# Gated per-id expert layer, then a top-2 expert feed-forward layer

A Trainium2 kernel in raw Bass, and a series of changes to it. Each change is traced through the code, then its result is given.

The kernel sorts token rows by the expert that their ids name into `TILES` tiles of 128 rows, and Pool gathers each tile into a slot of `x_ring` and later scatters it to `x1_rows`. For each tile, Vector computes the row statistics, Pool raises the variance plus `EPS` to the power -0.5, Vector normalises into `h`, and Tensor transposes and multiplies by context matrices that are held as high and low parts, with Scalar applying Silu between the two products. A second phase runs batch by batch: a gate chooses two experts, SP loads their weights, and Tensor, Scalar and Vector run the split-precision feed-forward layer and add the residual. Every engine has its own instruction stream, and only counting semaphores such as `ones_made`, `h_ready`, `hT_done` and `y_taken` order one engine against another.

## The inputs

The reference program's inputs, by name, type and shape:

~~~text
x: float32 [4, 512, 512]
itok_BxS_13_99985: int32 [4, 512]
ctx_2048: float32 [4, 512, 512]
g_xattn: float32 [1]
g_ffn: float32 [1]
L0_ffn_gate_W: float32 [6, 512]
L0_ffn_W1: float32 [6, 512, 352]
L0_ffn_b1: float32 [6, 352]
L0_ffn_W2: float32 [6, 352, 512]
L0_ffn_b2: float32 [6, 512]
~~~

## The kernel

This version passes the check below. Parts that the changes do not touch are left out, as marked.

~~~python
from contextlib import ExitStack
import math
import concourse.bass as bass
from concourse import mybir
FP32 = mybir.dt.float32
FP32R = mybir.dt.float32r
BF16 = mybir.dt.bfloat16
FP16 = mybir.dt.float16
I32 = mybir.dt.int32
U32 = mybir.dt.uint32
ALU = mybir.AluOpType
ACT = mybir.ActivationFunctionType
AX_X = mybir.AxisListType.X
P = 128
EPS = 1e-5
VOCAB = 25000
def at_least(engine, sem, value):
    if not (isinstance(value, int) and value <= 0):
        engine.wait_ge(sem, value)
def wait_apart(engine, sem, value, counted):
    engine.wait_ge(sem, value)
    if not isinstance(value, int):
        engine.sem_inc(counted, 1)
class Chain:
    def __init__(self, engine, sem, counted):
        self.engine, self.sem, self.counted, self.at = engine, sem, counted, 0
    def sign(self, ins):
        self.at = self.at + 1
        ins.then_inc(self.sem, 1)
        return self.at
    def wait(self, count, apart=False):
        if apart:
            wait_apart(self.engine, self.sem, count, self.counted)
        else:
            self.engine.wait_ge(self.sem, count)
    def run(self, ins, apart=False):
        self.wait(self.sign(ins), apart)
def flamingo_kernel(nc, x, ids, ctx, g_xattn, g_ffn, gate_w, w1, b1, w2, b2, out):
    B, S, D = x.shape
    E = ctx.shape[0]
    F1 = ctx.shape[1]
    NE, _, F2 = w1.shape
    N = B * S
    KD = D // P
    DS = D + 2
    KF1 = F1 // P
    IDC = N // P
    FIRST_BY_POOL = 3
    FAR = 1024.0
    AFTER_ROWS = E - 1
    WARM = (7, 10)
    TILES = N // P + E - 1
    RING = 6
    LOOPED = (TILES - RING + 1) // RING * RING
    AHEAD = 4
    TT = S // P
    EARLY = TT + E - 1
    PREP = TILES - 7
    LATER = TILES - E
    BY_ACT = (0, 1)
    BY_DVE = tuple(n for n in range(E * KD) if n not in BY_ACT)
    FC = -(-F2 // P)
    MA = F2 - (FC - 1) * P
    MB = P - MA
    LW = F2 - MB - (FC - 1) * P
    TABLES = KD + 2 * FC + 1
    ORDER = (tuple(range(FC)), (0, FC - 1, 1))
    REST = (FC - 1) * P
    W1N = KD * P + KD * REST
    WN = W1N + FC * D
    PARTS = [slice(0, KD * P), slice(KD * P, W1N), slice(W1N, WN)]
    EXPERT_IDS = VOCAB // E
    assert N <= 2048 and AHEAD == E and E + 1 == RING - 1
    assert EARLY < RING + 2 and TILES - 7 > EARLY + 2 and F1 == D and MA % 32 == 0 and FC == 3 and 2 * LW == P and B >= 2
    x_rows = x.rearrange("b s d -> (b s) d")
    x1_rows = nc.dram_tensor("x1_scratch", [N + TILES * P, DS], FP32, kind="Internal").ap()
    with ExitStack() as stack:
        def sb(name, shape, dt=FP32):
            return stack.enter_context(nc.sbuf_tensor(name, shape, dt))
        def sem(name):
            return stack.enter_context(nc.semaphore(name))
        banks = [stack.enter_context(nc.psum_tensor(f"bank{i}", [P, 512], FP32)) for i in range(8)]
# ... lines 83 to 99 left out
        CTX = E * KD * F1 * 4
        FIRST = [TT * D * 4, 2 * S * 4, KD * S * 4, KD * S * 4, X1B * 4]
        region = (nc.sbuf_base + 31) // 32 * 32
        sb("region", [P, (2 * CTX + sum(FIRST)) // 4])
        def at(name, shape, dt, offset):
            return nc.alloc_sbuf_tensor_at(name, shape, dt, offset=region + offset)
# ... lines 106 to 117 left out
        def hT_of(j):
            return (hT1_hi, hT1_lo) if j == 1 else (hT_hi, hT_lo)
        def hT_bank(j):
            return aT_ps if j == 1 else hT_ps
        def z_bank(j):
            return y_ps if j == 0 else z_ps
        x1_odd = at("x1_odd", [P, X1B], FP32, (2 * KD + FC) * S * 4)
        def x1_of(b, start, size):
            return (x1_odd if b % 2 else x1_even)[:, start:start + size]
        def mix_bank(b):
            return t_ps[1] if b else o_ps[0]
        def rest_of(tensor, start, stop):
            return tensor[:, PARTS[1]].rearrange("p (k f) -> p k f", k=KD)[:, :, start:stop]
# ... lines 131 to 153 left out
        used = [IDC * 2 * TILES // 2]
        def table(*shape):
            start = used[0]
            used[0] = start + math.prod(shape)
            assert used[0] <= WN - D
            flat = w_raw[0][:, start:used[0]]
            if len(shape) == 1:
                return flat
            return flat.rearrange("p (a b) -> p a b", b=shape[1])
        col_i = table(P).bitcast(I32)
        col = sb("col", [P, P])
        part_i = sb("part_i", [P, 1], I32)
        part = sb("part", [P, 1])
        below = sb("below", [P, P], BF16)
        early = sb("early", [P, P], BF16)
        ones_h = sb("ones_h", [P, P], BF16)
        half = sb("half", [P, 1])
        slot_i = sb("slot_i", [P, TILES], I32)
        slot = sb("slot", [P, TILES])
        ids_i = sb("ids_i", [P, IDC], I32)
        ids_f = sb("ids_f", [P, IDC])
        least = table(E + 1, IDC)
        member = table(E, IDC)
        scan0 = sb("scan0", [P, 1 + E * IDC])
# ... lines 178 to 196 left out
        DIGITS = 2
        tile_hot = w_raw[0][:, 0:IDC * DIGITS * LATER // 2].bitcast(FP16).rearrange("p (c g j) -> p c g j", g=DIGITS, j=LATER)
        slot_hot = w_raw[1][:, 0:IDC * P // 2].bitcast(FP16).rearrange("p (c s) -> p c s", s=P)
        FIRST_AT = IDC * P // 2
# ... lines 201 to 265 left out
        hi_done = [sem(f"hi_done{s}") for s in range(2)]
        lo_done = [sem(f"lo_done{s}") for s in range(2)]
        hid_done, gelu_done, a2_ready = sem("hid_done"), sem("gelu_done"), sem("a2_ready")
        pair_done, o_done, o_taken, out_stored = sem("pair_done"), sem("o_done"), sem("o_taken"), sem("out_stored")
        pads_made, waited = sem("pads_made"), sem("waited")
        b1_padded, masks_made = sem("b1_padded"), sem("masks_made")
        half_copied, folded = sem("half_copied"), sem("folded")
        tiles_landed, warmed = sem("tiles_landed"), sem("warmed")
        ctx_rest_done, ctx_lo_by_act = sem("ctx_rest_done"), sem("ctx_lo_by_act")
        block = stack.enter_context(nc.Block())
        W1_REST_DMAS, W2_DMAS = (2, 1), (3, 9)
        def b1_of(s, c, rows, e):
            place = (KD + s * FC + c) * NE
            return tables[rows, place:place + NE][:, bass.ds(e, 1)]
        primed = (o_taken, out_stored, gelu_done, a2_ready)
        def wait_primed(engine, sem, value):
            engine.wait_ge(sem, value + 1)
# ... lines 283 to 288 left out
        def _(sp):
# ... lines 290 to 300 left out
            def load_experts(b):
# ... lines 302 to 306 left out
                def w1_cols(e, start, stop):
                    return w1[bass.ds(e, 1), :, start:stop].rearrange("o (k p) f -> p (o k) f", p=P)
                def w2_rows(e, start, stop):
                    return w2[bass.ds(e, 1), start:stop].rearrange("o f d -> (o f) d")
                def w2_blocks(e, start):
                    return w2[bass.ds(e, 1), start:start + full].rearrange("o (c p) d -> p (o c) d", p=P)
                last = slice(W1N + (FC - 1) * D, WN)
                blocks = [raw[:, W1N:W1N + (FC - 1) * D].rearrange("p (c d) -> p c d", d=D) for raw in w_raw]
                if b > 0:
                    sp.wait_ge(lo_done[0], len(PARTS) * b)
                sp.dma_start(part_of(first, 0), w1_cols(one, 0, P)).then_inc(w1_here[0], 16)
                sp.dma_start(rest_of(first, 0, P + MA), w1_cols(one, P, F2)).then_inc(w1_rest_here[0], 16)
# ... lines 319 to 322 left out
                if b > 0:
                    sp.wait_ge(lo_done[1], len(PARTS) * b)
                sp.dma_start(part_of(second, 0), w1_cols(two, MB, MB + P)).then_inc(w1_here[1], 16)
                sp.dma_start(rest_of(second, 0, P + LW), w1_cols(two, MB + P, F2)).then_inc(w1_rest_here[1], 16)
# ... lines 327 to 337 left out
            sp.wait_ge(ctxT_done, E * KD)
            sp.wait_ge(tiles_landed, EARLY)
            load_x1(0)
            sp.wait_ge(rows_done, 1)
            sp.wait_ge(pads_made, 2)
            load_experts(0)
            sp.wait_ge(tiles_landed, TILES)
            for b in range(0, B - 1):
                wait_apart(sp, h2_ready, TT * b + TT, waited)
# ... lines 347 to 351 left out
            wait_primed(sp, out_stored, 16 * TT * B)
        @block.gpsimd
        def _(pool):
            pool.iota(col_i[:, :], [[1, P]], base=0, channel_multiplier=0).then_inc(iota_made, 1)
            pool.iota(part_i[:, :], [[0, 1]], base=0, channel_multiplier=1).then_inc(iota_made, 1)
            pool.iota(slot_i[:, :], [[P, TILES]], base=N, channel_multiplier=1).then_inc(iota_made, 1)
            pool.iota(token_i[:, :], [[1, IDC]], base=0, channel_multiplier=IDC).then_inc(token_made, 1)
            pool.memset(half[:, :], -0.5).then_inc(pool_step, 1)
            pool.wait_ge(pool_step, 1)
            chain = Chain(pool, pool_step, waited)
            chain.at = 1
            pool.memset(b1_rows[:, 0:MA], 0.0).then_inc(b1_padded, 1)
            pool.memset(b1_rows[:, MA + F2:4 * P], 0.0).then_inc(b1_padded, 1)
# ... lines 365 to 370 left out
            pool.wait_ge(masks_made, 6)
            pool.tensor_tensor(bias_mask[:, 0:2], bias_mask[:, 0:2], bias_mix[:, 0:2], ALU.add).then_inc(masks_made, 1)
            pool.wait_ge(pslot_done, 1)
            for c in range(FIRST_BY_POOL):
                pool.tensor_scalar(slot_hot[:, c, :], col_h[:, :], pslot[:, c:c + 1], None, ALU.is_equal).then_inc(slot_hot_done, 1)
            def gather(j, r):
                pool.indirect_dma_start(x_ring[:, r * DS:r * DS + D], None, x_rows,
                                        bass.IndirectOffsetOnAxis(get_rows[:, j:j + 1], 0)).then_inc(gathered[r], 16)
            def inverse_root(j):
                pool.wait_ge(ve_ready, j + 1)
                pool.tensor_tensor(rstd1[:, :], ve1[:, :], half[:, 0:1],
                                   ALU.pow).then_inc(rstd_ready, 1)
            def scatter(j, r):
                pool.wait_ge(x1_ready, j + 1)
                deviation = x_ring[:, (r + 1) * DS - 1:(r + 1) * DS]
                chain.run(pool.tensor_tensor(deviation, deviation, half[:, 0:1], ALU.pow), apart=True)
                pool.indirect_dma_start(x1_rows, bass.IndirectOffsetOnAxis(put_rows[:, j:j + 1], 0),
                                        x_ring[:, r * DS:(r + 1) * DS], None).then_inc(scattered[r], 16)
            def landed(j):
                pool.wait_ge(scattered[j % RING], 16 * (j // RING) + 16)
                pool.sem_inc(tiles_landed, 1)
            pool.wait_ge(first_routed, 2)
# ... lines 393 to 397 left out
            def by_expert(values):
                return values.unsqueeze(2).to_broadcast([P, E, IDC])
# ... lines 400 to 412 left out
            run(pool.tensor_tensor(ahead[:, :], jump[:, 0, :], jump[:, 1, :], ALU.add))
            pool.tensor_tensor(ptile[:, :], own_tile[:, :], ahead[:, :], ALU.add).then_inc(ptile_made, 1)
            inverse_root(E - 1)
            pool.wait_ge(routed, 2)
            gather(E, E)
            scatter(0, 0)
            inverse_root(AHEAD)
            gather(RING - 1, RING - 1)
            for k in range(0, LOOPED // RING):
                for r in range(1, RING + 1):
                    j = k * RING + r
                    scatter(j, r % RING)
                    inverse_root(j + AHEAD)
                    pool.wait_ge(scattered[r - 1], 16 * k + 16)
                    pool.sem_inc(tiles_landed, 1)
                    gather(j + RING - 1, r - 1)
            for j in range(LOOPED + 1, TILES):
                scatter(j, j % RING)
                landed(j - 1)
                if j + RING - 1 < TILES:
                    gather(j + RING - 1, (j - 1) % RING)
                if j + AHEAD < TILES:
                    inverse_root(j + AHEAD)
            landed(TILES - 1)
        @block.vector
        def _(dve):
            chain = Chain(dve, dve_step, waited)
            run = chain.run
            dve.memset(ones_h[:, :], 1.0).then_inc(ones_made, 1)
            dve.memset(ones[:, :], 1.0).then_inc(ones_made, 1)
            dve.wait_ge(iota_made, 3)
            dve.tensor_copy(part[:, :], part_i[:, :]).then_inc(part_made, 1)
            run(dve.tensor_copy(col[:, :], col_i[:, :]))
            dve.wait_ge(part_made, 1)
            dve.tensor_scalar(ident[:, :], col[:, :], part[:, 0:1], None, ALU.is_equal).then_inc(consts_made, 1)
            dve.tensor_scalar(below[:, :], col[:, :], part[:, 0:1], None, ALU.is_gt).then_inc(consts_made, 1)
            dve.tensor_scalar(neg_ident[:, :], col[:, :], part[:, 0:1], -1.0, ALU.is_equal, ALU.mult).then_inc(consts_made, 1)
            dve.wait_ge(ones_made, 2)
            dve.tensor_scalar(early[:, :], ones[:, :], part[:, 0:1], float(S // IDC), ALU.mult, ALU.is_lt).then_inc(consts_made, 1)
            dve.tensor_copy(col_h[:, :], col[:, :]).then_inc(tables_made, 1)
            dve.memset(eps_row[:, 0:1], 0.0).then_inc(tables_made, 1)
# ... lines 454 to 466 left out
            with nc.allow_low_precision(reason="counts up to the number of columns are exact in bfloat16"):
                dve.tensor_reduce(rowcnt[:, :], member[:, :, :], AX_X, ALU.add).then_inc(rowcnt_done, 1)
            flat = member[:, :, :].rearrange("p e c -> p (e c)")
            run(dve.tensor_tensor_scan(scan0[:, 1:1 + E * IDC], ones[:, 0:E * IDC], flat, 0.0, ALU.mult, ALU.add))
# ... lines 471 to 473 left out
            SHIFT = P.bit_length() - 1
            def by_expert(values):
                return values.unsqueeze(2).to_broadcast([P, E, IDC])
# ... lines 477 to 505 left out
            run(dve.tensor_tensor(ntile[:, E:2 * E], ntile[:, E:2 * E], ntile[:, 0:E], ALU.subtract))
            dve.tensor_tensor_scan(ends[:, :], ones[:, 0:2 * E], ntile[:, :], float(E), ALU.mult, ALU.add).then_inc(ext_made, 1)
            def rows_of(place, bank, size, signal):
                run(dve.scalar_tensor_tensor(unused[:, place], bank[:, size:2 * size], 1.0, slot[:, place], ALU.subtract, ALU.mult))
                run(dve.tensor_tensor(rows_f[:, place], bank[:, 0:size], unused[:, place], ALU.subtract))
                dve.tensor_scalar(get_rows[:, place], rows_f[:, place], float(N - 1), None, ALU.min).then_inc(signal, 1)
                dve.tensor_copy(put_rows[:, place], rows_f[:, place]).then_inc(signal, 1)
            dve.wait_ge(first_rows_done, 1)
            rows_of(slice(0, E), aT_ps, E, first_routed)
            def ring_row(j, start, size):
                return x_ring[:, bass.ds((j % RING) * DS + start, size)]
            def rows_statistics(j):
                dve.wait_ge(gathered[j % RING], 16 * (j // RING) + 16)
                run(dve.bn_stats(stats1[:, :], ring_row(j, 0, D)), apart=True)
                run(dve.bn_aggr(mv1[:, :], stats1[:, :]))
                dve.tensor_scalar(ve1[:, :], mv1[:, 1:2], EPS, None, ALU.add).then_inc(ve_ready, 1)
            def residual(j, bank=y_ps):
                dve.wait_ge(y_done, j + 1)
                place = ring_row(j, 0, D)
                dve.scalar_tensor_tensor(place, bank[:, :], tg[:, 0:1], place, ALU.mult, ALU.add).then_inc(y_taken, 1)
                wait_apart(dve, y_taken, j + 1, waited)
                run(dve.bn_stats(stats2[:, :], ring_row(j, 0, D)), apart=True)
                run(dve.bn_aggr(mv2[:, :], stats2[:, :]))
                dve.tensor_tensor(ring_row(j, D, 2), mv2[:, :], eps_row[:, :], ALU.add).then_inc(x1_ready, 1)
            def normalise(j):
                dve.wait_ge(rstd_ready, j + 1)
                at_least(dve, hT_done, j)
                dve.tensor_scalar(h[:, :], ring_row(j, 0, D), mv1[:, 0:1], rstd1[:, :],
                                  ALU.subtract, ALU.mult).then_inc(h_ready, 1)
            def h_low(j):
                dve.wait_ge(hT_hi_done, j + 1)
                hi, lo = hT_of(j)
                dve.tensor_tensor(lo[:, :, :].rearrange("p k t -> p (k t)"), hT_bank(j)[:, :],
                                  hi[:, :, :].rearrange("p k t -> p (k t)").bitcast(FP32),
                                  ALU.subtract).then_inc(hT_lo_done, 1)
            def a_low(j, bank=aT_ps, hi=aT_hi, lo=aT_lo):
                dve.wait_ge(aT_hi_done, j + 1)
                dve.tensor_tensor(lo[:, :, :].rearrange("p k t -> p (k t)"), bank[:, :],
                                  hi[:, :, :].rearrange("p k t -> p (k t)").bitcast(FP32),
                                  ALU.subtract).then_inc(aT_lo_done, 1)
            def up(j):
                dve.wait_ge(silu_done, j + 1)
                dve.tensor_tensor(a[:, :], z_bank(j)[:, :], a[:, :], ALU.mult).then_inc(a_ready, 1)
            def ctx_low(n):
                dve.wait_ge(ctx_hi_done, n + 1)
                dve.tensor_tensor(ctx_lo[:, n * F1:(n + 1) * F1], o_ps[n % 4][:, :],
                                  ctx_hi[:, n * F1:(n + 1) * F1].bitcast(FP32), ALU.subtract).then_inc(ctx_lo_done, 1)
# ... lines 553 to 558 left out
            ctx_low(9)
            dve.wait_ge(tg_done, 1)
            h_low(0)
            normalise(1)
# ... lines 563 to 587 left out
            chain.wait(ended_by)
            dve.scalar_tensor_tensor(te_i[:, :], ended[:, :, E - 1], -float(E), te[:, :], ALU.mult, ALU.add).then_inc(te_made, 1)
            residual(0)
            ctx_low(14)
            dve.wait_ge(rows_done, 1)
            rows_of(slice(E, TILES), o_ps[0], LATER, routed)
            ctx_low(15)
            for j in range(2, PREP):
                a_low(j - 1)
                if j > 2:
                    normalise(j + 1)
                    residual(j - 2)
                h_low(j + 1)
                up(j)
                rows_statistics(j + 2)
            def ffn_normalise(b, ts=range(TT)):
                at_least(dve, h2T_done, KD * b)
                for t in ts:
                    dve.wait_ge(x1_here[t], 16 * b + 16)
                    dve.tensor_scalar(h2[:, t * D:(t + 1) * D], x1_of(b, t * DS, D), x1_of(b, t * DS + D, 1),
                                      x1_of(b, t * DS + D + 1, 1), ALU.subtract, ALU.mult).then_inc(h2_ready, 1)
# ... lines 609 to 614 left out
            def scale_logits(b):
                dve.wait_ge(logit_done, b + 1)
                run(dve.tensor_scalar(logit[:, :], t_ps[0][0:1, 0:NE], 1.0 / S, None, ALU.mult))
                dve.tensor_reduce(neg_max[:, :], logit[:, :], AX_X, ALU.max, negate=True).then_inc(neg_max_ready, 1)
            def choose(b):
                dve.wait_ge(expo_done, b + 1)
# ... lines 621 to 624 left out
            def mixing(b):
                run(dve.tensor_tensor(tsum[:, :], top[:, 0:1], top[:, 1:2], ALU.add))
                run(dve.reciprocal(tinv[:, :], tsum[:, :]))
                run(dve.tensor_scalar(mix1[:, 0:2], top[:, 0:2], tinv[:, 0:1], tg[0:1, 1:2], ALU.mult, ALU.mult))
                run(dve.tensor_copy(mix1[:, 2:4].bitcast(FP32R), mix1[:, 0:2]))
                dve.tensor_tensor(mix1[:, 4:6], mix1[:, 0:2], mix1[:, 2:4], ALU.subtract).then_inc(mix1_ready, 1)
            def spread_mix(b):
                dve.wait_ge(mix_spread, b + 1)
                spread, at = mix_bank(b), (b % 2) * 3
                dve.tensor_copy(mix[:, at:at + 2], spread[:, 0:2])
                dve.tensor_copy(mix[0:MA, at + 2:at + 3], spread[0:MA, 0:1])
                dve.tensor_copy(mix[MA:P, at + 2:at + 3], spread[MA:P, 1:2])
                run(dve.tensor_tensor(bias_mix[LW:P, :], spread[LW:P, 2:6], bias_mask[LW:P, :], ALU.mult))
                dve.tensor_reduce(bias_of[LW:P, b % 2:b % 2 + 1], bias_mix[LW:P, :], AX_X, ALU.add).then_inc(mix_ready, 1)
            def split_low(b, s, piece):
                dve.wait_ge(hi_done[s], len(PARTS) * b + piece + 1)
                raw, hi, lo = w_raw[s], w_hi[s], w_lo[s]
                if s == 0 or piece == 0:
                    dve.tensor_tensor(part_of(lo, piece), part_of(raw, piece), part_of(hi, piece).bitcast(FP32),
                                      ALU.subtract).then_inc(lo_done[s], 1)
                elif piece == 1:
                    dve.tensor_tensor(rest_of(hi, P + LW, REST), rest_of(raw, P, P + LW), rest_of(hi, P, P + LW).bitcast(FP32),
                                      ALU.subtract)
                    dve.tensor_tensor(rest_of(lo, 0, P), rest_of(raw, 0, P), rest_of(hi, 0, P).bitcast(FP32),
                                      ALU.subtract).then_inc(lo_done[s], 1)
                else:
                    dve.tensor_tensor(lo[:, W1N:WN - D], raw[:, W1N:WN - D], hi[:, W1N:WN - D].bitcast(FP32),
                                      ALU.subtract).then_inc(lo_done[s], 1)
            def split_low_last(b):
                dve.wait_ge(hi_done[1], len(PARTS) * (b + 1))
                raw, hi, lo = w_raw[1], w_hi[1], w_lo[1]
                last = slice(WN - D, WN)
                dve.tensor_tensor(lo[MA:P, last], b2_rows[MA:P, :], lo[MA:P, last].bitcast(FP32), ALU.subtract)
                dve.tensor_tensor(lo[0:LW, last], raw[0:LW, last], hi[0:LW, last].bitcast(FP32), ALU.subtract)
            def fold(b):
                dve.wait_ge(half_copied, b + 1)
                bank = hid_ps[(FC + ORDER[1].index(FC - 1)) % 2]
                dve.tensor_tensor(act[0:LW, 0, :], bank[0:LW, :], act[0:LW, 0, :], ALU.add).then_inc(folded, 1)
            def fill_bias(b):
                dve.tensor_scalar(a2_lo[LW:P, FC - 1, :].rearrange("p (t s) -> p t s", s=P),
# ... lines 665 to 687 left out
            def finish(b):
                for t in range(TT):
                    dve.wait_ge(o_done, TT * b + t + 1)
                    place = x1_of(b, t * DS, D)
                    dve.tensor_tensor(place, o_ps[t][:, :], place, ALU.add).then_inc(o_taken, 1)
            for j in range(PREP, TILES):
                if j == PREP + 5:
                    dve.wait_ge(masks_made, 7)
                    spread_mix(0)
                if j == PREP + 3:
                    scale_logits(0)
                a_low(j - 1)
                if j + 1 < TILES:
                    normalise(j + 1)
                residual(j - 2)
                if j == PREP + 4:
                    mixing(0)
                if j + 1 < TILES:
                    h_low(j + 1)
                up(j)
                if j + 2 < TILES:
                    rows_statistics(j + 2)
                if j < PREP + 2:
                    half_of_batch = TT // 2 * (j - PREP)
                    ffn_normalise(0, range(half_of_batch, half_of_batch + TT // 2))
                if j == PREP + 3:
                    choose(0)
                if PREP + 3 <= j:
# ... lines 716 to 723 left out
            residual(TILES - 1, aT_ps)
            def batch(b, more):
                weigh(b, 0, 0)
                weigh(b, 0, 1)
                split_low(b, 1, 0)
                split_low(b, 1, 1)
                weigh(b, 0, 2)
                if more:
                    ffn_normalise(b + 1)
                split_low_last(b)
                if more:
                    ffn_h_low(b + 1, t_ps)
                    scale_logits(b + 1)
                    choose(b + 1)
                    mixing(b + 1)
                split_low(b, 1, 2)
                weigh(b, 1, 0)
                fill_bias(b)
                fold(b)
                weigh_last(b)
                weigh(b, 1, 1)
                if more:
                    spread_mix(b + 1)
                    for piece in range(len(PARTS)):
                        split_low(b + 1, 0, piece)
                finish(b)
# ... lines 750 to 753 left out
        def _(sc):
# ... lines 755 to 766 left out
            def silu_of(j):
                sc.wait_ge(z_done, j + 1)
                sc.activation(a[:, :], z_bank(j)[:, :], ACT.Silu).then_inc(silu_done, 1)
            warming = Chain(sc, warmed, waited)
            def bring_tables(function):
                warming.run(sc.activation(warm[:, :], tg[0:1, :], function))
            def ctx_high(n):
                sc.wait_ge(ctxT_done, n + 1)
                sc.activation(ctx_hi[:, n * F1:(n + 1) * F1], o_ps[n % 4][:, :], ACT.Copy).then_inc(ctx_hi_done, 1)
            def ctx_low_alone(n):
                sc.wait_ge(ctx_rest_done, BY_ACT.index(n) + 1)
                sc.activation(ctx_lo[:, n * F1:(n + 1) * F1], o_ps[n % 4][:, :], ACT.Copy).then_inc(ctx_lo_by_act, 1)
            sc.wait_ge(tanh_in, 1)
            sc.activation(tg[:, :], z_ps[:, 0:2], ACT.Tanh).then_inc(tg_done, 1)
            sc.wait_ge(tg_done, 1)
            bring_tables(ACT.Silu)
            ctx_high(0)
# ... lines 784 to 790 left out
            sc.wait_ge(gwT_done, 1)
            sc.activation(tables[:, :], y_ps[:, 0:TABLES * NE], ACT.Copy).then_inc(gwT_copied, 1)
            for n in range(8, 12):
                ctx_high(n)
# ... lines 795 to 859 left out
            sc.wait_ge(gwT_copied, 1)
            def batch(b, more):
                bring_tables(ACT.Gelu)
                wait_apart(sc, gate_ready, b + 1, waited)
                chosen = [sc.value_load(top_idx[0:1, s:s + 1], min_val=0, max_val=NE - 1) for s in range(2)]
                gelu_of(b, 0, 0, chosen)
                split_high(b, 1, 0)
                split_high(b, 1, 1)
                gelu_of(b, 0, 1, chosen)
                split_high(b, 1, 2)
                for c in range(2, FC):
                    gelu_of(b, 0, c, chosen)
                if more:
                    ffn_h_high(b + 1, t_ps)
                    bring_tables(ACT.Exp)
                    exponents(b + 1)
                    bring_tables(ACT.Gelu)
                for c in ORDER[1]:
                    gelu_of(b, 1, c, chosen)
                if more:
                    for piece in range(len(PARTS)):
                        split_high(b + 1, 0, piece)
            for b in range(0, B - 1):
                batch(b, True)
            batch(B - 1, False)
        @block.tensor
        def _(pe):
            def warm_up(count):
                for _ in range(count):
                    pe.transpose(o_ps[3][:, 0:P], ident[:, :], ident[:, :])
            pe.wait_ge(ones_made, 1)
            for _ in range(WARM[0]):
                pe.matmul(o_ps[3][:, :], ones_h[:, :], ones_h[:, :].unsqueeze(1).to_broadcast([P, 4, P]), start=True, stop=True)
            pe.wait_ge(consts_made, 4)
            pe.wait_ge(ones_made, 2)
            pe.wait_ge(rowcnt_done, 1)
            pe.matmul(hT_ps[:, 0:E], below[:, :], rowcnt[:, :], start=True, stop=True)
            pe.matmul(hT_ps[:, E:2 * E], early[:, :], rowcnt[:, :], start=True, stop=True)
            pe.matmul(hT_ps[:, 2 * E:3 * E], ones_h[:, :], rowcnt[:, :], start=True, stop=True).then_inc(counts_done, 1)
            def spread_gates():
                pe.wait_ge(gates_here, 32)
                pe.matmul(z_ps[:, 0:2], ones[0:1, :], gates_in[0:1, :], start=True, stop=True).then_inc(tanh_in, 1)
            def turn_small_tables():
                pe.wait_ge(gw_here, 32)
                for k in range(KD):
                    pe.transpose(y_ps[:, k * NE:(k + 1) * NE], gw_rows[:, k * P:(k + 1) * P], ident[0:NE, 0:NE])
                pe.wait_ge(b1_padded, 2)
                starts = [MA, MA + P, MA + 2 * P, MA + MB, MA + MB + P, MA + MB + 2 * P, 0]
                for c, start in enumerate(starts):
                    last = pe.transpose(y_ps[:, (KD + c) * NE:(KD + c + 1) * NE], b1_rows[:, start:start + P], ident[0:NE, 0:NE])
                last.then_inc(gwT_done, 1)
            def invert(bank, slots, tiles, size):
                for c in range(IDC):
                    last = pe.matmul(bank[:, 0:DIGITS * size], slots[:, c, :],
# ... lines 914 to 921 left out
            def transpose_h(j):
                pe.wait_ge(h_ready, j + 1)
                at_least(pe, hT_lo_done, j if j > 1 else 0)
                for k in range(KD):
                    last = pe.transpose(hT_bank(j)[:, k * P:(k + 1) * P], h[:, k * P:(k + 1) * P], ident[:, :])
                last.then_inc(hT_done, 1)
            def transpose_a(j, bank=aT_ps):
                pe.wait_ge(a_ready, j + 1)
                if j == 0:
                    pe.wait_ge(hT_lo_done, 2)
                at_least(pe, aT_lo_done, j)
                for k in range(KF1):
                    last = pe.transpose(bank[:, k * P:(k + 1) * P], a[:, k * P:(k + 1) * P], ident[:, :])
                last.then_inc(aT_done, 1)
            def expert_of(j):
                return j if j < E else pe.value_load(te_i[0:1, bass.ds(j - E, 1)], min_val=0, max_val=E - 1)
            def expert_product(e, dst, src_hi, src_lo, lo_done, count, first_wait=None, middle=None, between=None):
                def product(k, src, weights, first, last):
                    return pe.matmul(dst[:, :], src[:, k, :], weights[:, bass.ds(e * (KD * F1) + k * F1, F1)],
# ... lines 941 to 947 left out
                if middle:
                    middle()
                pe.wait_ge(lo_done, count)
                for k in range(KD):
                    if between and k == KD - 1:
# ... lines 953 to 955 left out
            def by_act_until(n):
                return sum(m < n for m in BY_ACT)
            def by_dve_until(n):
                return sum(m < n for m in BY_DVE)
            def first_product(j, e, middle=None):
                def low_context():
                    pe.wait_ge(ctx_lo_by_act, by_act_until((j + 1) * KD))
                    pe.wait_ge(ctx_lo_done, by_dve_until((j + 1) * KD))
                pe.wait_ge(hT_hi_done, j + 1)
                at_least(pe, a_ready, j if j > 1 else 0)
                if j < E:
                    pe.wait_ge(ctx_hi_done, (j + 1) * KD)
                hi, lo = hT_of(j)
                expert_product(e, z_bank(j), hi, lo, hT_lo_done, j + 1, low_context if j < E else None,
                               middle).then_inc(z_done, 1)
            def second_product(j, e, between=None):
                pe.wait_ge(aT_hi_done, j + 1)
                at_least(pe, y_taken, j)
                expert_product(e, y_ps, aT_hi, aT_lo, aT_lo_done, j + 1, between=between).then_inc(y_done, 1)
            def transpose_ctx(n):
                e, k = divmod(n, KD)
                if k == 0:
                    pe.wait_ge(ctx_here[e], 16)
                if n >= 4 and n - 4 in BY_ACT:
                    pe.wait_ge(ctx_lo_by_act, by_act_until(n - 3))
                elif n >= 4:
                    pe.wait_ge(ctx_lo_done, by_dve_until(n - 3))
                for m in range(KF1):
                    last = pe.transpose(o_ps[n % 4][:, m * P:(m + 1) * P], raw_ctx[:, e, m, k * P:(k + 1) * P], ident[:, :])
                last.then_inc(ctxT_done, 1)
            def rest_of_ctx(n):
                pe.wait_ge(ctx_hi_done, n + 1)
                e, k = divmod(n, KD)
                for m in range(KF1):
                    pe.matmul(o_ps[n % 4][:, m * P:(m + 1) * P], raw_ctx[:, e, m, k * P:(k + 1) * P],
                              ident[:, :], is_transpose=True, start=(m == 0), stop=False)
                pe.matmul(o_ps[n % 4][:, :], neg_ident[:, :], ctx_hi[:, n * F1:(n + 1) * F1],
                          start=False, stop=True).then_inc(ctx_rest_done, 1)
            spread_gates()
            warm_up(WARM[1])
            transpose_ctx(0)
            transpose_ctx(1)
            transpose_ctx(2)
            rest_of_ctx(0)
            pe.wait_ge(slot_hot_done, IDC)
            pe.wait_ge(first_hot_done, 1)
            invert(aT_ps, slot_hot, first_hot, E).then_inc(first_rows_done, 1)
            transpose_ctx(3)
            rest_of_ctx(1)
            for n in range(4, 8):
                transpose_ctx(n)
            turn_small_tables()
            for n in range(8, 12):
                transpose_ctx(n)
            transpose_h(0)
            first_product(0, 0, lambda: transpose_h(1))
            first_product(1, 1)
            transpose_a(0)
            transpose_h(2)
            transpose_ctx(12)
            transpose_ctx(13)
            second_product(0, 0)
# ... lines 1018 to 1020 left out
            pe.wait_ge(ctx_lo_done, by_dve_until(13))
            invert(o_ps[0], slot_hot, tile_hot, LATER).then_inc(rows_done, 1)
            def tile_step(j):
                if j == E:
                    pe.wait_ge(te_made, 1)
                e_before, e = expert_of(j - 1), expert_of(j)
                transpose_a(j - 1)
                first_product(j, e)
                transpose_h(j + 1)
                second_product(j - 1, e_before)
            for j in range(2, PREP):
                tile_step(j)
            def transpose_h2(b, ks):
                pe.wait_ge(h2_ready, TT * b + TT)
                for k in ks:
# ... lines 1036 to 1042 left out
            def transpose_first_h2():
                pe.wait_ge(h2_ready, TT)
                for k in range(KD):
                    for t in range(TT):
                        last = pe.transpose(o_ps[k][:, t * P:(t + 1) * P],
                                            h2[:, t * D + k * P:t * D + (k + 1) * P], ident[:, :])
                    last.then_inc(h2T_done, 1)
            def logits(b):
                if isinstance(b, int) and b == 0:
                    pe.wait_ge(h2T_hi_done, KD)
                    pe.wait_ge(hT_lo_done, PREP + 4)
                else:
                    pe.wait_ge(h2T_hi_done, KD * b + KD)
                    pe.wait_ge(h2T_lo_done, KD * b + KD - 1)
                for k in range(KD):
                    last = pe.matmul(t_ps[0][0:1, 0:NE], hsum[:, k:k + 1], gwT[:, k, :], start=(k == 0), stop=(k == KD - 1))
                last.then_inc(logit_done, 1)
            def spread_mix(b):
                pe.wait_ge(mix1_ready, b + 1)
                pe.matmul(mix_bank(b)[:, 0:6], ones[0:1, :], mix1[:, :], start=True, stop=True).then_inc(mix_spread, 1)
            def hidden_block(b, s, c, k):
                if k == 0:
                    pe.wait_ge(lo_done[s], len(PARTS) * b + min(c, 1) + 1)
                if c == 0:
                    pe.wait_ge(h2T_lo_done, KD * b + k + 1)
                col0 = k * P if c == 0 else KD * P + k * REST + (c - 1) * P
                bank = hid_ps[(s * FC + ORDER[s].index(c)) % 2]
                if s == 1 and c == FC - 1:
                    h_hi, h_lo = h2T_of(b, k)
                    both, high = w_hi[1][:, col0:col0 + P], w_hi[1][:, col0:col0 + LW]
                    if k < KD - 1:
                        pe.matmul(bank[:, :], both, h_hi, start=(k == 0), stop=False)
                    last = pe.matmul(bank[0:LW, :], high, h_lo, start=False, stop=False)
                    if k == KD - 1:
                        last = pe.matmul(bank[:, :], both, h_hi, start=False, stop=True)
                    return last
                return split_product(bank[:, :], (w_hi[s][:, col0:col0 + P], w_lo[s][:, col0:col0 + P]),
                                     h2T_of(b, k), k == 0, k == KD - 1)
            def hidden(b, s, more=False):
                for n, c in enumerate(ORDER[s]):
                    k6 = s * FC + n
                    wait_primed(pe, gelu_done, 2 * FC * b + max(k6 - 1, 0))
                    for k in range(1 if b == 0 and k6 == 0 else 0, KD):
                        last = hidden_block(b, s, c, k)
                    last.then_inc(hid_done, 1)
                    if more and b == 0 and n == 0:
                        logits(b + 1)
                    if more and n == (1 if b == 0 else 0):
                        spread_mix(b + 1)
            def output(b, s, cs, ts=range(TT)):
                pe.wait_ge(lo_done[s], len(PARTS) * (b + 1))
                for c in cs:
                    pe.wait_ge(a2_ready, (2 * b + s) * FC + ORDER[s].index(c) + 2)
                if s == 0 and cs[0] == 0:
                    wait_primed(pe, o_taken, TT * b)
                for t in ts:
                    for c in cs:
                        place = slice(W1N + c * D, W1N + (c + 1) * D)
                        a2 = (a2_hi[:, c, t * P:(t + 1) * P], a2_lo[:, c, t * P:(t + 1) * P])
                        if s == 1 and c == FC - 1:
                            pe.matmul(o_ps[t][:, :], a2[0], w_hi[1][:, place], start=False, stop=False)
                            last = pe.matmul(o_ps[t][:, :], a2[1], w_lo[1][:, place], start=False, stop=False)
                        else:
                            last = split_product(o_ps[t][:, :], a2, (w_hi[s][:, place], w_lo[s][:, place]),
                                                 s == 0 and c == 0, s == 1 and c == ORDER[1][-1])
                    if s == 1 and cs[-1] == ORDER[1][-1]:
                        last.then_inc(o_done, 1)
                return last
            e_before, e = expert_of(PREP - 1), expert_of(PREP)
            for j in range(PREP, TILES):
                transpose_a(j - 1)
                if j == PREP + 3:
                    logits(0)
                first_product(j, e)
                if j == PREP + 3:
                    pe.wait_ge(neg_max_ready, 1)
                if j + 1 < TILES:
                    transpose_h(j + 1)
                    if j == PREP + 2:
                        transpose_first_h2()
                    second_product(j - 1, e_before)
                    e_before, e = e, expert_of(j + 1)
                else:
                    second_product(j - 1, e_before, lambda: transpose_a(TILES - 1, hT_ps))
                if j == PREP + 4:
# ... lines 1128 to 1134 left out
            full = list(range(FC - 1))
            def batch(b, more):
                hidden(b, 0)
                output(b, 0, full)
                if more and b > 0:
                    transpose_h2(b + 1, (0, 1))
                output(b, 0, [FC - 1], range(0, TT // 2))
                if more:
                    transpose_h2(b + 1, (2, 3) if b > 0 else (0, 1))
                output(b, 0, [FC - 1], range(TT // 2, TT)).then_inc(pair_done, 1)
                if more and b > 0:
                    logits(b + 1)
                elif more:
                    transpose_h2(b + 1, (2, 3))
                hidden(b, 1, more)
                for c in ORDER[1]:
                    output(b, 1, [c])
# ... lines 1152 to 1154 left out
_INS = ["x", "itok_BxS_13_99985", "ctx_2048", "g_xattn", "g_ffn", "L0_ffn_gate_W", "L0_ffn_W1", "L0_ffn_b1",
        "L0_ffn_W2", "L0_ffn_b2"]
def kernel(**inputs):
# ... lines 1158 to 1163 left out
    for name in _INS:
        a = _np.ascontiguousarray(inputs[name])
        arrays[f"in_{name}"] = a
        args.append(nc.dram_tensor(f"in_{name}", a.shape, _mybir.dt.from_np(a.dtype), kind="ExternalInput").ap())
    shape = inputs["x"].shape
    args.append(nc.dram_tensor("out_0", shape, _mybir.dt.float32, kind="ExternalOutput").ap())
# ... lines 1170 to 1173 left out
~~~

## The check

Each version is built for the chip and then run in the instruction-level simulator with its race detector on. The run must end, and the outputs must be finite and agree with the reference within bounds. A version can fail by a data race (a PSUM bank conflict among them), a semaphore race, a deadlock, NaN or inf, wrong values, a read of memory that it has not written, or a refusal by the build. The simulator fills memory that was never written with NaN and refuses most reads of bytes that still belong to an earlier tile.

## Change 1, to the kernel above

~~~diff
--- before.py
+++ after.py
@@ -355,6 +355,7 @@
             pool.iota(col_i[:, :], [[1, P]], base=0, channel_multiplier=0).then_inc(iota_made, 1)
             pool.iota(part_i[:, :], [[0, 1]], base=0, channel_multiplier=1).then_inc(iota_made, 1)
             pool.iota(slot_i[:, :], [[P, TILES]], base=N, channel_multiplier=1).then_inc(iota_made, 1)
+            pool.memset(ones_h[:, :], 1.0).then_inc(ones_made, 1)
             pool.iota(token_i[:, :], [[1, IDC]], base=0, channel_multiplier=IDC).then_inc(token_made, 1)
             pool.memset(half[:, :], -0.5).then_inc(pool_step, 1)
             pool.wait_ge(pool_step, 1)
~~~

The change adds a Pool memset of `ones_h` that increments `ones_made`, and keeps the two Vector memsets that increment the same semaphore. Two things are to be checked: whether the two writes of `ones_h` are ordered against each other and against its readers, and whether every wait on `ones_made` still proves that the buffer read after it has been written.

`pool.memset(ones_h[:, :], 1.0).then_inc(ones_made, 1)` stands fourth in Pool's stream, after three iotas, and no `wait_ge` precedes it. `dve.memset(ones_h[:, :], 1.0).then_inc(ones_made, 1)` is Vector's first instruction, also without a wait. The Trainium skill's architecture page says that engines run in parallel and synchronise only through semaphores. Two engines therefore write the same buffer with nothing ordering them, which is a data race. The readers fare no better: `pe.wait_ge(ones_made, 1)` passes after whichever memset ends first, and the warm-up matmuls then read `ones_h` unordered against the other one.

`ones_made` now receives three increments against waits for 1 and 2. `pe.wait_ge(ones_made, 1)`, which guards the warm-up matmuls' read of `ones_h`, can be met by either memset of `ones_h`, so its count no longer proves one definite write. This second fault comes later, because the extra increment exists only once the racing write has ended.

Both memsets store 1.0, so a chip would leave the same contents in `ones_h`; the check rejects the unordered writes themselves.

Verdict: it fails with a data race.

Result: the version failed with a data race.

~~~text
RaceCondition: Single-core race (core 0)
WRITE(ones_h) without proper synchronization with prior op WRITE(ones_h) which is DVE instruction #1, but this WRITE is only synchronized with DVE instructions through #0.
Prior Instruction I-751 : DVE Memset out=[dt.bfloat16@ones_h_set:[[128, 128], [1, 128]]] mode=Const constant=16256  update:S[ones_made]++1
Current Instruction I-450 :  PL Memset out=[dt.bfloat16@ones_h_set:[[128, 128], [1, 128]]] mode=Const constant=16256  update:S[ones_made]++1
~~~

## Change 2, to the kernel above

~~~diff
--- before.py
+++ after.py
@@ -48,7 +48,7 @@
     FIRST_BY_POOL = 3
     FAR = 1024.0
     AFTER_ROWS = E - 1
-    WARM = (7, 10)
+    WARM = (14, 10)
     TILES = N // P + E - 1
     RING = 6
     LOOPED = (TILES - RING + 1) // RING * RING
@@ -355,6 +355,7 @@
             pool.iota(col_i[:, :], [[1, P]], base=0, channel_multiplier=0).then_inc(iota_made, 1)
             pool.iota(part_i[:, :], [[0, 1]], base=0, channel_multiplier=1).then_inc(iota_made, 1)
             pool.iota(slot_i[:, :], [[P, TILES]], base=N, channel_multiplier=1).then_inc(iota_made, 1)
+            pool.memset(ones_h[:, :], 1.0).then_inc(ones_made, 1)
             pool.iota(token_i[:, :], [[1, IDC]], base=0, channel_multiplier=IDC).then_inc(token_made, 1)
             pool.memset(half[:, :], -0.5).then_inc(pool_step, 1)
             pool.wait_ge(pool_step, 1)
@@ -438,7 +439,6 @@
         def _(dve):
             chain = Chain(dve, dve_step, waited)
             run = chain.run
-            dve.memset(ones_h[:, :], 1.0).then_inc(ones_made, 1)
             dve.memset(ones[:, :], 1.0).then_inc(ones_made, 1)
             dve.wait_ge(iota_made, 3)
             dve.tensor_copy(part[:, :], part_i[:, :]).then_inc(part_made, 1)
@@ -884,12 +884,11 @@
             batch(B - 1, False)
         @block.tensor
         def _(pe):
-            def warm_up(count):
+            def warm_up(count, square):
                 for _ in range(count):
-                    pe.transpose(o_ps[3][:, 0:P], ident[:, :], ident[:, :])
+                    pe.transpose(o_ps[3][:, 0:P], square[:, :], square[:, :])
             pe.wait_ge(ones_made, 1)
-            for _ in range(WARM[0]):
-                pe.matmul(o_ps[3][:, :], ones_h[:, :], ones_h[:, :].unsqueeze(1).to_broadcast([P, 4, P]), start=True, stop=True)
+            warm_up(WARM[0], ones)
             pe.wait_ge(consts_made, 4)
             pe.wait_ge(ones_made, 2)
             pe.wait_ge(rowcnt_done, 1)
@@ -992,7 +991,7 @@
                 pe.matmul(o_ps[n % 4][:, :], neg_ident[:, :], ctx_hi[:, n * F1:(n + 1) * F1],
                           start=False, stop=True).then_inc(ctx_rest_done, 1)
             spread_gates()
-            warm_up(WARM[1])
+            warm_up(WARM[1], ident)
             transpose_ctx(0)
             transpose_ctx(1)
             transpose_ctx(2)
~~~

The change moves the memset of `ones_h` from Vector to Pool and replaces the first warm-up matmuls with fourteen transposes of `ones`. Two things are to be checked: whether `pe.wait_ge(ones_made, 1)` proves that `ones` is written before `warm_up(WARM[0], ones)` reads it, and whether `ones_h` is complete before the matmul that ends with `counts_done` reads it.

`ones_made` receives two increments, now from different engines: Vector's `dve.memset(ones[:, :], 1.0)`, its first instruction, and Pool's `pool.memset(ones_h[:, :], 1.0)`, after three iotas. Neither engine waits for anything before its memset. Tensor waits with `pe.wait_ge(ones_made, 1)` and then runs `warm_up(WARM[0], ones)`, whose fourteen transposes read `ones` as both operands. A count of 1 is reached by either memset. If Pool's ends first, the wait passes on `ones_h` while `ones` is still unwritten. Pool's three iotas are no ordering between engines, since the Trainium skill's architecture page has them meet only at semaphores. The wait is a semaphore race.

The three count matmuls stand behind `pe.wait_ge(ones_made, 2)`. With exactly two increments, 2 needs both memsets, so `ones_h` is complete before the matmul that signals `counts_done`. That place holds.

The ten later transposes of `ident` overwrite `o_ps[3][:, 0:P]`, so on a chip the early read spoils only discarded values. The check still rejects a wait that two engines can satisfy.

Verdict: it fails with a semaphore race.

Result: the version failed with a semaphore race.

~~~text
SemaphoreRace: PE (I-2387) waits for semaphore $108 ones_made >= 1, which can be met by DVE (I-751) (incremented it to 1) and also by Pool (I-450) (incremented it to 2): on hardware the wait may pass after either.
~~~

## Change 3, to the kernel above

~~~diff
--- before.py
+++ after.py
@@ -438,7 +438,6 @@
         def _(dve):
             chain = Chain(dve, dve_step, waited)
             run = chain.run
-            dve.memset(ones_h[:, :], 1.0).then_inc(ones_made, 1)
             dve.memset(ones[:, :], 1.0).then_inc(ones_made, 1)
             dve.wait_ge(iota_made, 3)
             dve.tensor_copy(part[:, :], part_i[:, :]).then_inc(part_made, 1)
~~~

The change deletes the Vector engine's memset of `ones_h` together with its increment of `ones_made`. Two things are to be checked: whether `ones_h` is still written before the Tensor engine's warm-up and count matmuls read it, and whether `ones_made` still reaches the 2 that `dve.wait_ge(ones_made, 2)` and `pe.wait_ge(ones_made, 2)` require.

The deleted line is the memset that wrote `ones_h` and gave `ones_made` its first increment. Vector's first instruction is now `dve.memset(ones[:, :], 1.0).then_inc(ones_made, 1)`, a write of another buffer. Tensor begins with `pe.wait_ge(ones_made, 1)`, which that increment satisfies. The next instruction is the first of `WARM[0]` = 7 matmuls, with `ones_h[:, :]` as the stationary operand and its broadcast as the moving one. Its wait has proved `ones` only, so both operands come from memory that was never written.

For the second place, one increment remains against two waits for 2. Vector stops at `dve.wait_ge(ones_made, 2)` before writing `early`, so `consts_made` stays at 3, and Tensor, past its warm-up, would stop at `pe.wait_ge(consts_made, 4)`. That is a deadlock of its own.

The unwritten read is met first: it needs nothing but Vector's opening memset, while Tensor reaches the stalled wait only after all seven warm-up matmuls. The harm is not confined to warming, since the count matmul signalling `counts_done` also takes `ones_h`.

Verdict: it reads memory that it has not written, or goes out of bounds.

Result: the version read memory that it had not written, or went out of bounds.

~~~text
RuntimeError: Attempt to read data for sbuf tensor ones_h (id: 47) accessed memory that's uninitialized
~~~
